# A change to a kernel

A Trainium2 kernel in raw Bass. Each change is traced through the code before it is run; then its result is given, and at the end why.

## The inputs

The reference program's inputs, by name, type and shape:

~~~text
x: float32 [32, 128, 512]
ctx_512: float32 [32, 128, 128]
g_xattn: float32 [1]
g_ffn: float32 [1]
L0_ffn_Wr: float32 [512, 7]
L0_ffn_br: float32 [7]
L0_ffn_gate_bias: float32 [7]
L0_ffn_Wup: float32 [7, 512, 512]
L0_ffn_bup: float32 [7, 512]
L0_ffn_Wgate: float32 [7, 512, 512]
L0_ffn_bgate: float32 [7, 512]
L0_ffn_Wdown: float32 [7, 512, 512]
L0_ffn_bdown: float32 [7, 512]
L0_ffn_Wsu: float32 [512, 512]
L0_ffn_bsu: float32 [512]
L0_ffn_Wsg: float32 [512, 512]
L0_ffn_bsg: float32 [512]
L0_ffn_Wsd: float32 [512, 512]
L0_ffn_bsd: float32 [512]
~~~

## The kernel

This version passes the check below. Parts that the changes do not touch are left out, as marked.

~~~python
import concourse.bass as bass
from concourse import mybir
from contextlib import ExitStack
import numpy as np
F32 = mybir.dt.float32
F16 = mybir.dt.float16
I32 = mybir.dt.int32
ALU = mybir.AluOpType
ACT = mybir.ActivationFunctionType
AX = mybir.AxisListType
P = 128
NB = 32
HID = 512
KT = HID // P
CTX = 128
NH = 32
NKV = 8
D = HID // NH
UNITS = 4
HPU = NH // UNITS
BLK = NH // 2
E_R = 7
E_ALL = 8
TT = 256
EPS = 1e-5
WS = 64.0
BIG = 3.0e38
STRIP = 2 * D
VW = STRIP
HPG = NH // NKV
SLOT_TILES = NB * P * 2 // TT + E_R - 1
SH_TILES = NB * P // TT
SH_A = SH_TILES // 2
N_TILES = SLOT_TILES + SH_TILES
SH_B0 = SH_A + SLOT_TILES
R_COLS = SLOT_TILES * TT // P
EARLY = NB * SH_A // SH_TILES
HOT_TILES = SH_A - 4
MID = NB * P // 2
XC = 8
ROOTS = (0, 1)
def need(eng, sem, value):
    if isinstance(value, int) and value <= 0:
        return
    eng.wait_ge(sem, value)
def program(nc, a, out):
    ctx = ExitStack()
    phase = ExitStack()
    with ctx:
        def sb(name, shape, dt, where=ctx):
            return where.enter_context(nc.sbuf_tensor(name, shape, dt))
        def sem(name):
            return ctx.enter_context(nc.semaphore(name))
        wsc = nc.dram_tensor("wsc", (E_ALL * KT, 3, P, 2 * HID), F16, kind="Internal").ap()
        xnd = nc.dram_tensor("xnd", (NB * P, 2 * HID), F16, kind="Internal").ap()
        ysl = nc.dram_tensor("ysl", (SH_B0 * TT, HID), F32, kind="Internal").ap()
        X = sb("X", [P, NB, HID], F32)
        id16 = sb("id16", [P, P], F16)
        id32 = sb("id32", [P, P], F32)
        tri = sb("tri", [P, P], F16)
        one16 = sb("one16", [P, P], F16)
# ... lines 62 to 65 left out
        ln = sb("ln", [P, 6, NB], F32)
# ... lines 67 to 113 left out
        def sa(name, shape, dt):
            return sb(name, shape, dt, phase)
        C = sa("C", [P, NB, NKV * D], F32)
        qx = sa("qx", [P, 2, HPG, NKV, STRIP], F32)
        qT = sa("qT", [P, 4, 2, HPG, P], F32)
        kT = sa("kT", [P, 4, 2, P], F32)
        negm = sa("negm", [P, 2, BLK], F32)
        negT = sa("negT", [BLK, 2, P], F32)
        Pt = sa("Pt", [P, UNITS, HPU, P], F32)
        Va = sa("Va", [P, 4, NKV, VW], F32)
        oT = sa("oT", [P, 2, HID], F32)
        rec = sa("rec", [P, 2, NH // 2], F32)
        att = sa("att", [P, 2, HID], F32)
        wst = sa("wst", [P, 2, 3, HID], F32)
# ... lines 128 to 140 left out
        PS = [ctx.enter_context(nc.psum_tensor(f"PS{i}", [P, 2, 512], F32)) for i in range(4)]
        S = {}
        for n in ("const_in wr_in id_ready vone tanh_done var1 std1 ln1_ready chain chainp "
                  "xq_ready tk_done tq0_done tq1_done kT_ready qT0_ready qT1_ready "
                  "va_ready oT_ready otr_done m_done max_done negx_done negT_ready t_done exp_done pv_done att_ready x1_ready rec_done st2_ready "
                  "w64_ready whi_ready wlo_ready "
                  "var2 std2 ln2_ready x2n_ready x2h_ready x2l_ready t2_done x2T_ready gate_done wrs_ready wrh_ready "
# ... lines 148 to 151 left out
        neg_in = [sem(f"neg_in{j}") for j in range(2)]
        x_in = [sem(f"x_in{c}") for c in range(XC)]
        c_in = [sem(f"c_in{c}") for c in range(2)]
        w_in = [sem(f"w_in{j}") for j in range(2)]
# ... lines 156 to 168 left out
        Mb, Tb = PS[0], PS[1]
        Rb = PS[2]
        Ob = PS[3]
        Rb16 = [Rb[:, j, :].bitcast(F16).rearrange("p (n c) -> p n c", c=P) for j in range(2)]
        Rb32 = [Rb[:, j, :].rearrange("p (n c) -> p n c", c=P) for j in range(2)]
        AT = Ob[:, 0, :]
        Obv = Ob[:, 1, :].rearrange("p (h c) -> p h c", c=VW)
        Obt = Ob[:, 1, :].rearrange("p (c h d) -> p c h d", c=4, h=4)
        NT = Ob[0:BLK, 1, 0:P]
        LG = PS[0][:, 0, 0:NB * 8].rearrange("p (b e) -> p b e", e=8)
        def over_batches(eng, body):
            body(0, 0, 0)
            body(0, 1, 1)
            with eng.Fori(0, (NB - 4) // 4) as i:
                for k in range(4):
                    body(2 * i + 1 + k // 2, k % 2, (k + 2) % 4)
            body(NB // 2 - 1, 0, NB % 4 + 2)
            body(NB // 2 - 1, 1, NB % 4 + 3)
        def follow(half, par, quad, n):
            b = par + n
            if isinstance(half, int) and 2 * half + b >= NB:
                return None
            return half + b // 2, b % 2, (quad + n) % 4
        def number(half, par):
            return 2 * half + par
# ... lines 194 to 197 left out
        def tokens(half, shared=None):
# ... lines 199 to 216 left out
        def _(sp):
            def load_w(b, par):
                sp.dma_start(wst[:, par, :, :], a["wall"][b]).then_inc(w_in[par], 16)
# ... lines 220 to 222 left out
            def load_rows(cs):
                for c in cs:
                    sp.dma_start(X[:, c * n:(c + 1) * n, :], xv[:, c * n:(c + 1) * n, :]).then_inc(x_in[c], 16)
# ... lines 226 to 232 left out
            sp.dma_start(gbb[:, :], a["gbias"].unsqueeze(0).to_broadcast([P, E_R])).then_inc(S["const_in"], 16)
            sp.dma_start(wr32[:, :, :], a["wr"].rearrange("(k p) e -> p k e", p=P)).then_inc(S["wr_in"], 16)
            load_rows([1, 2, 3])
            def neg_rows(half, par, quad, pair):
                sp.wait_ge(S["negT_ready"], 2 * number(half, par) + pair + 1)
                sp.dma_start(qT[D::STRIP, quad, pair, :, :], negT[:, pair, :]).then_inc(neg_in[pair], 16)
            def store_w(half, par, last):
                b = number(half, par)
                sp.wait_ge(S["wlo_ready"], b + 1)
                sp.dma_start(wsc[bass.ds(b, 1)].rearrange("o l p r -> (o p) l r"),
                             whl[:, par, :, :, :].rearrange("p l h c -> p l (h c)")).then_inc(w_out[par], 16)
                if not last:
                    load_w(b + 2, par)
            neg_rows(0, 0, 0, 0)
            load_rows([4, 5])
            sp.dma_start(C[:, n:NB, :], ctxv[:, n:NB, :]).then_inc(c_in[1], 16)
            neg_rows(0, 0, 0, 1)
            def body(half, par, quad):
                nx = follow(half, par, quad, 1)
                start = isinstance(half, int) and number(half, par) == 0
                if start:
                    load_rows([6, 7])
                if nx is not None:
                    neg_rows(*nx, 0)
                if not start:
                    pv = (half - 1, 1) if par == 0 else (half, 0)
                    store_w(*pv, nx is None)
                if nx is not None:
                    neg_rows(*nx, 1)
            over_batches(sp, body)
            def expert(i):
                return sp.value_load(etab[0:1, bass.ds(i, 1)], min_val=0, max_val=E_ALL - 1)
# ... lines 265 to 374 left out
        def _(g):
# ... lines 376 to 387 left out
            g.affine_select(out=tri[:, :], in_=one16[:, :], compare_op=ALU.is_gt, fill=0.0, base=0,
                            pattern=[[1, P]], channel_multiplier=-1).then_inc(S["id_ready"], 1)
            for par in range(2):
                g.memset(qx[:, par, :, :, D:STRIP], 0.0).then_inc(S["vone"], 1)
            g.memset(Va[:, :, :, :], 0.0).then_inc(S["vone"], 1)
            g.wait_ge(S["vone"], 3)
            g.memset(Va[:, :, :, D:D + 1], 1.0).then_inc(S["vone"], 1)
# ... lines 395 to 400 left out
            def values(half, par, quad):
                b = 2 * half + par
                need(g, S["pv_done"], 2 * (b - 3))
                g.tensor_copy(Va[:, quad, :, 0:D], C[:, bass.ds(b, 1), :].rearrange("p o (h d) -> p (o h) d", d=D)).then_inc(S["va_ready"], 1)
            def residual(half, par):
                b = 2 * half + par
                g.wait_ge(S["att_ready"], 2 * b + 2)
                xv = X[:, bass.ds(b, 1), :].rearrange("p o c -> p (o c)")
                g.tensor_tensor(xv, xv, att[:, par, :], ALU.add).then_inc(S["x1_ready"], 1)
            def weights64(half, par):
                g.wait_ge(w_in[par], 16 * (half + 1))
                if not isinstance(half, int):
                    g.nop(nofuse=True)
                g.tensor_scalar(wst[:, par, :, :], wst[:, par, :, :], WS, None, ALU.mult).then_inc(S["w64_ready"], 1)
            def weights_lo(half, par):
                b = 2 * half + par
                g.wait_ge(S["whi_ready"], b + 1)
                g.tensor_tensor(whl[:, par, :, 1, :], wst[:, par, :, :], whl[:, par, :, 0, :], ALU.subtract).then_inc(S["wlo_ready"], 1)
            g.wait_ge(c_in[0], 16)
            values(0, 0, 0)
            values(0, 1, 1)
            def body(half, par, quad):
                start = isinstance(half, int) and number(half, par) == 0
                pv = (half - 1, 1) if par == 0 else (half, 0)
                after = follow(half, par, quad, 2)
                if after is not None:
                    values(*after)
                if not start:
                    weights_lo(*pv)
                weights64(half, par)
                if not start:
                    residual(*pv)
                if isinstance(half, int) and number(half, par) == 1:
                    g.wait_ge(c_in[1], 16)
# ... lines 435 to 478 left out
        def _(act):
# ... lines 480 to 482 left out
            def root1(n, bs):
                act.wait_ge(S["var1"], n)
                act.activation(ln[:, 2, bs], mv1[:, bs, 1], ACT.Sqrt, bias=eps[:, 0:1]).then_inc(S["std1"], 1)
            root1(1, slice(0, NB // XC))
            act.wait_ge(S["ln1_ready"], 1)
            def queries(half, par):
                b = 2 * half + par
                need(act, S["tq1_done"], b - 1)
                act.activation(qx[:, par, :, :, 0:D].rearrange("p m k d -> p k m d"),
                               X[:, bass.ds(b, 1), :].rearrange("p o (k m d) -> p (o k) m d", m=HPG, d=D),
                               ACT.Identity, bias=ln[:, 1, bass.ds(b, 1)], scale=ln[:, 0, bass.ds(b, 1)]).then_inc(S["xq_ready"], 1)
            def evac_q0(half, par, quad):
                b = 2 * half + par
                act.wait_ge(S["tq0_done"], b + 1)
                act.activation(qT[:, quad, 0, :, :], Rb32[1], ACT.Copy).then_inc(S["qT0_ready"], 1)
            def exps(half, par, u):
                n = UNITS * (2 * half + par) + u
                need(act, S["pv_done"], 2 * (2 * half + par) + u // 2 - 1)
                for odd in range(2):
                    act.wait_ge(S["t_done"], 2 * n + odd + 1)
                    act.activation(Pt[:, u, odd * 4:odd * 4 + 4, :].rearrange("p h s -> p (h s)"), Tb[:, odd, :], ACT.Exp,
                                   scale=float(D) ** -0.5).then_inc(S["exp_done"], 1)
            def evac_o(half, par, hf):
                b = 2 * half + par
                act.wait_ge(S["pv_done"], 2 * b + hf + 1)
                need(act, S["otr_done"], 2 * b + hf - 1)
                act.activation(oT[:, hf, :], AT, ACT.Copy).then_inc(S["oT_ready"], 1)
            def weights_hi(half, par):
                b = 2 * half + par
                act.wait_ge(S["w64_ready"], b + 1)
                if not (isinstance(b, int) and b < 2):
                    act.wait_ge(w_out[par], 16 * half)
                act.activation(whl[:, par, :, 0, :], wst[:, par, :, :], ACT.Copy).then_inc(S["whi_ready"], 1)
            queries(0, 0)
            queries(0, 1)
            evac_q0(0, 0, 0)
            evac_q0(0, 1, 1)
            act.wait_ge(S["wrs_ready"], 1)
            act.activation(wrs[:, 0, :, :], wr32[:, :, :], ACT.Copy).then_inc(S["wrh_ready"], 1)
            def body(half, par, quad):
                after = follow(half, par, quad, 2)
                start = isinstance(half, int) and number(half, par) == 0
                if after is not None:
                    queries(*after[:2])
                exps(half, par, 0)
                if isinstance(half, int) and (half, par) == ROOTS:
                    root1(2, slice(NB // XC, NB))
                    act.wait_ge(S["ln1_ready"], 2)
                exps(half, par, 1)
                if not start:
                    evac_o(*((half - 1, 1) if par == 0 else (half, 0)), 1)
                if after is not None:
                    evac_q0(*after)
                exps(half, par, 2)
                weights_hi(half, par)
                exps(half, par, 3)
                evac_o(half, par, 0)
# ... lines 540 to 599 left out
        def _(v):
# ... lines 601 to 638 left out
                    v.wait_ge(S["ln1_ready"], 2)
                    v.wait_ge(S["wrh_ready"], 1)
                    v.tensor_tensor(wrs[:, 1, :, :], wr32[:, :, :], wrs[:, 0, :, :], ALU.subtract).then_inc(S["wrs_ready"], 1)
            def evac_k(half, par, quad):
                b = 2 * half + par
                v.wait_ge(S["tk_done"], b + 1)
                v.tensor_copy(kT[:, quad, :, :], Rb32[0][:, 0:2, :]).then_inc(S["kT_ready"], 1)
            def evac_q1(half, par, quad):
                b = 2 * half + par
                v.wait_ge(S["tq1_done"], b + 1)
                v.tensor_copy(qT[:, quad, 1, :, :], Rb32[0]).then_inc(S["qT1_ready"], 1)
            def maxes(half, par, u):
                b = number(half, par)
                if u % 2 == 0:
                    need(v, S["negx_done"], 2 * b - 1 + u // 2)
                for odd in range(2):
                    v.wait_ge(S["m_done"], 2 * (UNITS * b + u) + odd + 1)
                    s = u % 2 * 2 + odd
                    v.tensor_reduce(negm[:, u // 2, s * HPG:(s + 1) * HPG], Mb[:, odd, :].rearrange("p (j t) -> p j t", t=CTX),
                                    AX.X, ALU.max, negate=True).then_inc(S["max_done"], 1)
            def evac_neg(half, par, pair):
                b = number(half, par)
                v.wait_ge(S["negx_done"], 2 * b + pair + 1)
                need(v, neg_in[pair], 16 * b)
                v.tensor_copy(negT[:, pair, :], NT).then_inc(S["negT_ready"], 1)
            def normalise(half, par, hf):
                b = 2 * half + par
                v.wait_ge(S["otr_done"], 2 * b + hf + 1)
                v.reciprocal(rec[:, hf, :], Obv[:, :, D]).then_inc(S["rec_done"], 1)
                v.wait_ge(S["rec_done"], 2 * b + hf + 1)
                need(v, S["x1_ready"], b - 1)
                v.scalar_tensor_tensor(out=att[:, par, hf * 256:(hf + 1) * 256].rearrange("p (h d) -> p h d", d=D), in0=Obv[:, :, 0:D],
                                       scalar=tg[:, 0:1], in1=rec[:, hf, :].unsqueeze(2).to_broadcast([P, NH // 2, D]),
                                       op0=ALU.mult, op1=ALU.mult).then_inc(S["att_ready"], 1)
            def stats2(half, par):
                b = 2 * half + par
                v.wait_ge(S["x1_ready"], b + 1)
                v.bn_stats(st2[:, bass.ds(b, 1), :].rearrange("p o c -> p (o c)"),
                           X[:, bass.ds(b, 1), :].rearrange("p o c -> p (o c)")).then_inc(S["st2_ready"], 1)
            v.wait_ge(S["wr_in"], 16)
            v.tensor_scalar(wr32[:, :, :], wr32[:, :, :], WS, None, ALU.mult).then_inc(S["wrs_ready"], 1)
            evac_k(0, 0, 0)
            evac_q1(0, 0, 0)
            maxes(0, 0, 0)
            maxes(0, 0, 1)
            evac_neg(0, 0, 0)
            evac_k(0, 1, 1)
            maxes(0, 0, 2)
            maxes(0, 0, 3)
            evac_neg(0, 0, 1)
            maxes(0, 1, 0)
            evac_q1(0, 1, 1)
            def body(half, par, quad):
                nx = follow(half, par, quad, 1)
                after = follow(half, par, quad, 2)
                pv = (half - 1, 1) if par == 0 else (half, 0)
                start = isinstance(half, int) and number(half, par) == 0
                if nx is not None:
                    maxes(*nx[:2], 1)
                if not start:
                    normalise(*pv, 0)
                if after is not None:
                    evac_k(*after)
                if isinstance(half, int) and number(half, par) < 2:
                    late_stats1(number(half, par))
                if nx is not None:
                    maxes(*nx[:2], 2)
                    evac_neg(*nx[:2], 0)
                if not (isinstance(half, int) and number(half, par) < 2):
                    stats2(half - 1, par)
                if nx is not None:
                    maxes(*nx[:2], 3)
                if not start:
                    normalise(*pv, 1)
                if after is not None:
                    maxes(*after[:2], 0)
                if nx is not None:
                    evac_neg(*nx[:2], 1)
                if after is not None:
                    evac_q1(*after)
            over_batches(v, body)
            def stats_to(n, bs):
                v.wait_ge(S["st2_ready"], bs.stop)
                for b in range(bs.start, bs.stop):
                    ins = v.bn_aggr(mv2[:, b, :], st2[:, b, :])
                ins.then_inc(S["var2"], 1)
                v.wait_ge(S["std2"], n)
                v.wait_ge(S["var2"], n)
                rstd(mv2, ln2, bs).then_inc(S["ln2_ready"], 1)
                v.wait_ge(S["ln2_ready"], n)
# ... lines 729 to 747 left out
            def four(i, last):
                for k in range(4):
                    if not (last and k > 0):
                        norm2(4 * i + k + 3, (k + 3) % 4)
                    evac_x2(4 * i + k, k)
# ... lines 753 to 783 left out
            def place():
                v.wait_ge(S["rt_exp"], 1)
                v.wait_ge(S["rt_cnt"], 2)
                CNT = PS[2][:, 1, 0:NB * 8].rearrange("p (b e) -> p b e", e=8)
                RNK = PS[2][:, 0, 0:NB * 8].rearrange("p (b e) -> p b e", e=8)
# ... lines 789 to 951 left out
        def _(pe):
            pe.wait_ge(S["id_ready"], 4)
            pe.wait_ge(S["vone"], 4)
            def tr_k(half, par, quad):
                b = 2 * half + par
                pe.wait_ge(S["va_ready"], b + 1)
                need(pe, S["qT1_ready"], b)
                for g in range(2):
                    ins = pe.transpose(Rb32[0][:, g, :], Va[:, quad, 4 * g:4 * g + 4, :].rearrange("p k d -> p (k d)"), id32[:, :])
                ins.then_inc(S["tk_done"], 1)
            def tr_q(half, par, g):
                b = 2 * half + par
                if g == 0:
                    pe.wait_ge(S["xq_ready"], b + 1)
                    need(pe, S["qT0_ready"], b)
                else:
                    pe.wait_ge(S["kT_ready"], b + 1)
                for m in range(HPG):
                    ins = pe.transpose(Rb32[1 - g][:, m, :], qx[:, par, m, 4 * g:4 * g + 4, :].rearrange("p k d -> p (k d)"), id32[:, :])
                ins.then_inc(S["tq1_done"] if g else S["tq0_done"], 1)
            def strip(u, odd, rows):
                s = u % 2 * 2 + odd
                return slice(STRIP * s, STRIP * s + rows)
            def scores_max(half, par, quad, u):
                b = number(half, par)
                pe.wait_ge(S["kT_ready"], b + 1)
                pe.wait_ge(S["qT1_ready"] if u // 2 else S["qT0_ready"], b + 1)
                for odd in range(2):
                    need(pe, S["max_done"], 2 * (UNITS * b + u) + odd - 1)
                for m in range(HPG):
                    for odd in range(2):
                        rows = strip(u, odd, D)
                        ins = pe.matmul(Mb[:, odd, m * P:(m + 1) * P], qT[rows, quad, u // 2, m, :], kT[rows, quad, u // 2, :],
                                        start=True, stop=True)
                        if m == HPG - 1:
                            ins.then_inc(S["m_done"], 1)
            def scores_T(half, par, quad, u):
                b = number(half, par)
                pe.wait_ge(neg_in[u // 2], 16 * (b + 1))
                for odd in range(2):
                    need(pe, S["exp_done"], 2 * (UNITS * b + u) + odd - 1)
                    rows = strip(u, odd, D + 1)
                    pe.matmul(Tb[:, odd, :], kT[rows, quad, u // 2, :], qT[rows, quad, u // 2, :, :].rearrange("p m c -> p (m c)"),
                              start=True, stop=True).then_inc(S["t_done"], 1)
            def outputs(half, par, quad, hf):
                b = 2 * half + par
                pe.wait_ge(S["exp_done"], 2 * (UNITS * b + 2 * hf + 2))
                need(pe, S["oT_ready"], 2 * b + hf)
                for c in range(4):
                    u, odd = 2 * hf + c // 2, c % 2
                    heads = Pt[:, u, odd * HPG:(odd + 1) * HPG, :].rearrange("p m s -> p (m s)")
                    ins = pe.matmul(AT[VW * c:VW * (c + 1), :], Va[:, quad, 4 * hf + c, :], heads, start=True, stop=True)
                ins.then_inc(S["pv_done"], 1)
            def tr_o(half, par, hf):
                b = 2 * half + par
                pe.wait_ge(S["oT_ready"], 2 * b + hf + 1)
                before = 2 * b + 4 + hf
                pe.wait_ge(S["negT_ready"], min(before, 2 * NB) if isinstance(b, int) else before)
                need(pe, S["att_ready"], 2 * b + hf)
                for m in range(HPG):
                    ins = pe.transpose(Obt[:, :, m, :], oT[:, hf, m * P:(m + 1) * P], id32[:, :])
                ins.then_inc(S["otr_done"], 1)
            def tr_neg(half, par, pair):
                b = number(half, par)
                pe.wait_ge(S["max_done"], 2 * (UNITS * b + 2 * pair + 2))
                need(pe, S["negT_ready"], 2 * b + pair)
                need(pe, S["att_ready"], 2 * b - 3 + pair)
                pe.transpose(NT, negm[:, pair, :], id32[:, :]).then_inc(S["negx_done"], 1)
            tr_k(0, 0, 0)
            tr_q(0, 0, 0)
            tr_q(0, 0, 1)
            scores_max(0, 0, 0, 0)
            scores_max(0, 0, 0, 1)
            tr_neg(0, 0, 0)
            tr_k(0, 1, 1)
            tr_q(0, 1, 0)
            scores_max(0, 0, 0, 2)
            scores_max(0, 0, 0, 3)
            tr_neg(0, 0, 1)
            scores_max(0, 1, 1, 0)
            tr_q(0, 1, 1)
            def body(half, par, quad):
                nx = follow(half, par, quad, 1)
                after = follow(half, par, quad, 2)
                start = isinstance(half, int) and number(half, par) == 0
                pv = (*((half - 1, 1) if par == 0 else (half, 0)), (quad - 1) % 4)
                scores_T(half, par, quad, 0)
                if nx is not None:
                    scores_max(*nx, 1)
                if not start:
                    tr_o(*pv[:2], 0)
                if after is not None:
                    tr_k(*after)
                if not start:
                    outputs(*pv, 1)
                scores_T(half, par, quad, 1)
                if nx is not None:
                    scores_max(*nx, 2)
                    tr_neg(*nx[:2], 0)
                if after is not None:
                    tr_q(*after[:2], 0)
                scores_T(half, par, quad, 2)
                if nx is not None:
                    scores_max(*nx, 3)
                if not start:
                    tr_o(*pv[:2], 1)
                outputs(half, par, quad, 0)
                scores_T(half, par, quad, 3)
                if after is not None:
                    scores_max(*after, 0)
                if nx is not None:
                    tr_neg(*nx[:2], 1)
                if after is not None:
                    tr_q(*after[:2], 1)
            over_batches(pe, body)
            tr_o(NB // 2 - 1, 1, 0)
            outputs(NB // 2 - 1, 1, NB % 4 + 3, 1)
            tr_o(NB // 2 - 1, 1, 1)
            def tr_x2(b, k):
                pe.wait_ge(S["x2l_ready"], b + 1)
                need(pe, S["x2T_ready"], b - 1)
                for n in range(2 * KT):
                    ins = pe.transpose(Rb16[k % 2][:, n, :], xhl[:, k, n // KT, (n % KT) * P:(n % KT + 1) * P], id16[:, :])
                ins.then_inc(S["t2_done"], 1)
# ... lines 1076 to 1079 left out
                    ins = pe.matmul(PS[0][:, 0, bass.ds(b * 8, E_R)], xhT[:, k % 2, xh * KT + kt, :], wrs[:, wh, kt, :],
                                    start=(n == 0), stop=(n == len(terms) - 1))
                ins.then_inc(S["gate_done"], 1)
            pe.wait_ge(S["qT1_ready"], NB)
            pe.wait_ge(S["qT0_ready"], NB)
            pe.wait_ge(S["wrs_ready"], 2)
            pe.wait_ge(S["max_done"], 2 * UNITS * NB)
            tr_x2(0, 0)
            def four(i, last):
                for k in range(4):
                    if not (last and k == 3):
                        tr_x2(4 * i + k + 1, (k + 1) % 4)
                    gates(4 * i + k, k)
            four(0, False)
            with pe.Fori(1, NB // 4 - 1) as i:
                four(i, False)
            four(NB // 4 - 1, True)
            pe.wait_ge(S["exp_done"], 2 * UNITS * NB)
            pe.wait_ge(S["att_ready"], 2 * NB)
            def ranks():
                pe.wait_ge(S["rt_mask"], 1)
                pe.wait_ge(S["x2T_ready"], NB)
                mv = msum[:, :, :].rearrange("p b e -> p (b e)")
                pe.matmul(PS[2][:, 0, 0:NB * 8], tri[:, :], mv, start=True, stop=True).then_inc(S["rt_cnt"], 1)
                pe.matmul(PS[2][:, 1, 0:NB * 8], one16[:, :], mv, start=True, stop=True).then_inc(S["rt_cnt"], 1)
# ... lines 1105 to 1112 left out
            TERMS = [(w, x, k) for w, x in ((0, 0), (0, 1), (1, 0)) for k in range(KT)]
# ... lines 1114 to 1168 left out
def kernel(x, ctx_512, g_xattn, g_ffn, L0_ffn_Wr, L0_ffn_br, L0_ffn_gate_bias, L0_ffn_Wup, L0_ffn_bup, L0_ffn_Wgate,
# ... lines 1170 to 1185 left out
    for name, value in given.items():
        v = np.ascontiguousarray(value)
        arrays[f"in_{name}"] = v
        args[name] = nc.dram_tensor(f"in_{name}", v.shape, _mybir.dt.from_np(v.dtype), kind="ExternalInput").ap()
    out = nc.dram_tensor("out_0", (NB, P, HID), _mybir.dt.float32, kind="ExternalOutput").ap()
# ... lines 1191 to 1194 left out
~~~

## The check

Each version is built for the chip and then run in the instruction-level simulator with its race detector on. The run must end, and the outputs must be finite and agree with the reference within bounds. A version can fail by a data race, a semaphore race, a deadlock, NaN or inf, wrong values, a read of memory that it has not written, or a refusal by the build. The simulator fills memory that was never written with NaN and refuses most reads of bytes that still belong to an earlier tile. The race detector takes semaphore waits and drains, with what follows from them, as order. Queue order serves between TensorE's matmuls and transposes, except in the row-tile case below; on another engine it does not order a compute instruction's write after an earlier compute instruction's read, whatever the distance. It also counts as data races, when nothing orders them, two engines on one PSUM bank and 32-partition quadrant, reads included; two matmuls from different row tiles of one tiling mode into one bank and quadrant; and two Pool instructions in which different Q7 cores both read or both write the same 16 partitions, the cores being counted from each operand's start partition. A wait on an engine's compute instruction covers its earlier compute instructions. Most reads of SBUF or PSUM bytes last written under another tensor's name are refused, padding included.

## Change 1, to the kernel above

~~~diff
--- before.py
+++ after.py
@@ -114,11 +114,14 @@
         def sa(name, shape, dt):
             return sb(name, shape, dt, phase)
         C = sa("C", [P, NB, NKV * D], F32)
-        qx = sa("qx", [P, 2, HPG, NKV, STRIP], F32)
-        qT = sa("qT", [P, 4, 2, HPG, P], F32)
-        kT = sa("kT", [P, 4, 2, P], F32)
-        negm = sa("negm", [P, 2, BLK], F32)
-        negT = sa("negT", [BLK, 2, P], F32)
+        xn32 = sa("xn32", [P, 2, HID], F32)
+        qx = sa("qx", [P, 2, HPG, NKV, 2, D], F16)
+        kx = sa("kx", [P, 2, 2, NKV, 2, D], F16)
+        qT = sa("qT", [P, 4, 2, HPG, P], F16)
+        kT = sa("kT", [P, 4, 2, 2, P], F16)
+        negm = sa("negm", [P, 2, BLK], F16)
+        negT = sa("negT", [BLK, 2, P], F16)
+        negR = sa("negR", [P, 2, 2, HPG, P], F16)
         Pt = sa("Pt", [P, UNITS, HPU, P], F32)
         Va = sa("Va", [P, 4, NKV, VW], F32)
         oT = sa("oT", [P, 2, HID], F32)
@@ -141,7 +144,7 @@
         PS = [ctx.enter_context(nc.psum_tensor(f"PS{i}", [P, 2, 512], F32)) for i in range(4)]
         S = {}
         for n in ("const_in wr_in id_ready vone tanh_done var1 std1 ln1_ready chain chainp "
-                  "xq_ready tk_done tq0_done tq1_done kT_ready qT0_ready qT1_ready "
+                  "xn_ready kh_ready qh_ready k_split q_split tk_done tq_done kT_ready qT_ready "
                   "va_ready oT_ready otr_done m_done max_done negx_done negT_ready t_done exp_done pv_done att_ready x1_ready rec_done st2_ready "
                   "w64_ready whi_ready wlo_ready "
                   "var2 std2 ln2_ready x2n_ready x2h_ready x2l_ready t2_done x2T_ready gate_done wrs_ready wrh_ready "
@@ -170,11 +173,12 @@
         Rb = PS[2]
         Ob = PS[3]
         Rb16 = [Rb[:, j, :].bitcast(F16).rearrange("p (n c) -> p n c", c=P) for j in range(2)]
-        Rb32 = [Rb[:, j, :].rearrange("p (n c) -> p n c", c=P) for j in range(2)]
         AT = Ob[:, 0, :]
         Obv = Ob[:, 1, :].rearrange("p (h c) -> p h c", c=VW)
         Obt = Ob[:, 1, :].rearrange("p (c h d) -> p c h d", c=4, h=4)
-        NT = Ob[0:BLK, 1, 0:P]
+        Rk = Rb16[0][:, 0:4, :].rearrange("p (w g) c -> p w g c", w=2)
+        Rq = Rb16[1].rearrange("p (g m) c -> p g m c", g=2)
+        NT = Rb16[0][0:BLK, 4, :]
         LG = PS[0][:, 0, 0:NB * 8].rearrange("p (b e) -> p b e", e=8)
         def over_batches(eng, body):
             body(0, 0, 0)
@@ -233,9 +237,9 @@
             sp.dma_start(gbb[:, :], a["gbias"].unsqueeze(0).to_broadcast([P, E_R])).then_inc(S["const_in"], 16)
             sp.dma_start(wr32[:, :, :], a["wr"].rearrange("(k p) e -> p k e", p=P)).then_inc(S["wr_in"], 16)
             load_rows([1, 2, 3])
-            def neg_rows(half, par, quad, pair):
+            def neg_rows(half, par, pair):
                 sp.wait_ge(S["negT_ready"], 2 * number(half, par) + pair + 1)
-                sp.dma_start(qT[D::STRIP, quad, pair, :, :], negT[:, pair, :]).then_inc(neg_in[pair], 16)
+                sp.dma_start(negR[0::STRIP, par, pair, :, :], negT[:, pair, :]).then_inc(neg_in[pair], 16)
             def store_w(half, par, last):
                 b = number(half, par)
                 sp.wait_ge(S["wlo_ready"], b + 1)
@@ -243,22 +247,22 @@
                              whl[:, par, :, :, :].rearrange("p l h c -> p l (h c)")).then_inc(w_out[par], 16)
                 if not last:
                     load_w(b + 2, par)
-            neg_rows(0, 0, 0, 0)
+            neg_rows(0, 0, 0)
             load_rows([4, 5])
             sp.dma_start(C[:, n:NB, :], ctxv[:, n:NB, :]).then_inc(c_in[1], 16)
-            neg_rows(0, 0, 0, 1)
+            neg_rows(0, 0, 1)
             def body(half, par, quad):
                 nx = follow(half, par, quad, 1)
                 start = isinstance(half, int) and number(half, par) == 0
                 if start:
                     load_rows([6, 7])
                 if nx is not None:
-                    neg_rows(*nx, 0)
+                    neg_rows(*nx[:2], 0)
                 if not start:
                     pv = (half - 1, 1) if par == 0 else (half, 0)
                     store_w(*pv, nx is None)
                 if nx is not None:
-                    neg_rows(*nx, 1)
+                    neg_rows(*nx[:2], 1)
             over_batches(sp, body)
             def expert(i):
                 return sp.value_load(etab[0:1, bass.ds(i, 1)], min_val=0, max_val=E_ALL - 1)
@@ -388,7 +392,7 @@
             g.affine_select(out=tri[:, :], in_=one16[:, :], compare_op=ALU.is_gt, fill=0.0, base=0,
                             pattern=[[1, P]], channel_multiplier=-1).then_inc(S["id_ready"], 1)
             for par in range(2):
-                g.memset(qx[:, par, :, :, D:STRIP], 0.0).then_inc(S["vone"], 1)
+                g.memset(kx[:, par, 1, :, 1, :], 0.0).then_inc(S["vone"], 1)
             g.memset(Va[:, :, :, :], 0.0).then_inc(S["vone"], 1)
             g.wait_ge(S["vone"], 3)
             g.memset(Va[:, :, :, D:D + 1], 1.0).then_inc(S["vone"], 1)
@@ -402,16 +406,24 @@
                 b = 2 * half + par
                 need(g, S["pv_done"], 2 * (b - 3))
                 g.tensor_copy(Va[:, quad, :, 0:D], C[:, bass.ds(b, 1), :].rearrange("p o (h d) -> p (o h) d", d=D)).then_inc(S["va_ready"], 1)
+            def split_kq(half, par):
+                b = 2 * half + par
+                cv = C[:, bass.ds(b, 1), :].rearrange("p o (h d) -> p (o h) d", d=D)
+                need(g, S["tk_done"], b - 1)
+                g.wait_ge(S["kh_ready"], b + 1)
+                if not isinstance(half, int):
+                    g.nop(nofuse=True)
+                g.tensor_tensor(kx[:, par, 1, :, 0, :], cv, kx[:, par, 0, :, 0, :], ALU.subtract).then_inc(S["k_split"], 1)
+                g.wait_ge(S["qh_ready"], b + 1)
+                g.wait_ge(S["xn_ready"], b + 1)
+                xv = xn32[:, par, :].rearrange("p (k m d) -> p k m d", m=HPG, d=D)
+                g.tensor_tensor(qx[:, par, :, :, 1, :].rearrange("p m k d -> p k m d"), xv,
+                                qx[:, par, :, :, 0, :].rearrange("p m k d -> p k m d"), ALU.subtract).then_inc(S["q_split"], 1)
             def residual(half, par):
                 b = 2 * half + par
                 g.wait_ge(S["att_ready"], 2 * b + 2)
                 xv = X[:, bass.ds(b, 1), :].rearrange("p o c -> p (o c)")
                 g.tensor_tensor(xv, xv, att[:, par, :], ALU.add).then_inc(S["x1_ready"], 1)
-            def weights64(half, par):
-                g.wait_ge(w_in[par], 16 * (half + 1))
-                if not isinstance(half, int):
-                    g.nop(nofuse=True)
-                g.tensor_scalar(wst[:, par, :, :], wst[:, par, :, :], WS, None, ALU.mult).then_inc(S["w64_ready"], 1)
             def weights_lo(half, par):
                 b = 2 * half + par
                 g.wait_ge(S["whi_ready"], b + 1)
@@ -419,16 +431,17 @@
             g.wait_ge(c_in[0], 16)
             values(0, 0, 0)
             values(0, 1, 1)
+            split_kq(0, 0)
+            split_kq(0, 1)
             def body(half, par, quad):
                 start = isinstance(half, int) and number(half, par) == 0
                 pv = (half - 1, 1) if par == 0 else (half, 0)
                 after = follow(half, par, quad, 2)
                 if after is not None:
                     values(*after)
+                    split_kq(*after[:2])
                 if not start:
                     weights_lo(*pv)
-                weights64(half, par)
-                if not start:
                     residual(*pv)
                 if isinstance(half, int) and number(half, par) == 1:
                     g.wait_ge(c_in[1], 16)
@@ -485,23 +498,25 @@
                 act.activation(ln[:, 2, bs], mv1[:, bs, 1], ACT.Sqrt, bias=eps[:, 0:1]).then_inc(S["std1"], 1)
             root1(1, slice(0, NB // XC))
             act.wait_ge(S["ln1_ready"], 1)
-            def queries(half, par):
-                b = 2 * half + par
-                need(act, S["tq1_done"], b - 1)
-                act.activation(qx[:, par, :, :, 0:D].rearrange("p m k d -> p k m d"),
+            def high(half, par):
+                b = 2 * half + par
+                need(act, S["tk_done"], b - 1)
+                cv = C[:, bass.ds(b, 1), :].rearrange("p o (h d) -> p (o h) d", d=D)
+                act.activation(kx[:, par, 0, :, :, :], cv.unsqueeze(2).to_broadcast([P, NKV, 2, D]), ACT.Copy).then_inc(S["kh_ready"], 1)
+                need(act, S["tq_done"], b - 1)
+                act.activation(qx[:, par, :, :, 0, :].rearrange("p m k d -> p k m d"),
                                X[:, bass.ds(b, 1), :].rearrange("p o (k m d) -> p (o k) m d", m=HPG, d=D),
-                               ACT.Identity, bias=ln[:, 1, bass.ds(b, 1)], scale=ln[:, 0, bass.ds(b, 1)]).then_inc(S["xq_ready"], 1)
-            def evac_q0(half, par, quad):
-                b = 2 * half + par
-                act.wait_ge(S["tq0_done"], b + 1)
-                act.activation(qT[:, quad, 0, :, :], Rb32[1], ACT.Copy).then_inc(S["qT0_ready"], 1)
+                               ACT.Identity, bias=ln[:, 1, bass.ds(b, 1)], scale=ln[:, 0, bass.ds(b, 1)]).then_inc(S["qh_ready"], 1)
+            def evac_q(half, par, quad):
+                b = 2 * half + par
+                act.wait_ge(S["tq_done"], b + 1)
+                act.activation(qT[:, quad, :, :, :], Rq, ACT.Copy).then_inc(S["qT_ready"], 1)
             def exps(half, par, u):
                 n = UNITS * (2 * half + par) + u
                 need(act, S["pv_done"], 2 * (2 * half + par) + u // 2 - 1)
-                for odd in range(2):
-                    act.wait_ge(S["t_done"], 2 * n + odd + 1)
-                    act.activation(Pt[:, u, odd * 4:odd * 4 + 4, :].rearrange("p h s -> p (h s)"), Tb[:, odd, :], ACT.Exp,
-                                   scale=float(D) ** -0.5).then_inc(S["exp_done"], 1)
+                act.wait_ge(S["t_done"], n + 1)
+                act.activation(Pt[:, u, :, :].rearrange("p h s -> p (h s)"), Tb[:, :, :].rearrange("p o c -> p (o c)"), ACT.Exp,
+                               scale=float(D) ** -0.5).then_inc(S["exp_done"], 1)
             def evac_o(half, par, hf):
                 b = 2 * half + par
                 act.wait_ge(S["pv_done"], 2 * b + hf + 1)
@@ -513,26 +528,29 @@
                 if not (isinstance(b, int) and b < 2):
                     act.wait_ge(w_out[par], 16 * half)
                 act.activation(whl[:, par, :, 0, :], wst[:, par, :, :], ACT.Copy).then_inc(S["whi_ready"], 1)
-            queries(0, 0)
-            queries(0, 1)
-            evac_q0(0, 0, 0)
-            evac_q0(0, 1, 1)
+            act.wait_ge(S["vone"], 4)
+            act.wait_ge(c_in[0], 16)
+            high(0, 0)
+            high(0, 1)
+            evac_q(0, 0, 0)
+            evac_q(0, 1, 1)
             act.wait_ge(S["wrs_ready"], 1)
             act.activation(wrs[:, 0, :, :], wr32[:, :, :], ACT.Copy).then_inc(S["wrh_ready"], 1)
             def body(half, par, quad):
                 after = follow(half, par, quad, 2)
                 start = isinstance(half, int) and number(half, par) == 0
-                if after is not None:
-                    queries(*after[:2])
                 exps(half, par, 0)
                 if isinstance(half, int) and (half, par) == ROOTS:
                     root1(2, slice(NB // XC, NB))
                     act.wait_ge(S["ln1_ready"], 2)
+                    act.wait_ge(c_in[1], 16)
+                if after is not None:
+                    high(*after[:2])
                 exps(half, par, 1)
                 if not start:
                     evac_o(*((half - 1, 1) if par == 0 else (half, 0)), 1)
                 if after is not None:
-                    evac_q0(*after)
+                    evac_q(*after)
                 exps(half, par, 2)
                 weights_hi(half, par)
                 exps(half, par, 3)
@@ -639,23 +657,22 @@
                     v.wait_ge(S["ln1_ready"], 2)
                     v.wait_ge(S["wrh_ready"], 1)
                     v.tensor_tensor(wrs[:, 1, :, :], wr32[:, :, :], wrs[:, 0, :, :], ALU.subtract).then_inc(S["wrs_ready"], 1)
+            def norm1(half, par):
+                b = 2 * half + par
+                need(v, S["q_split"], b - 1)
+                v.tensor_scalar(xn32[:, par, :], X[:, bass.ds(b, 1), :].rearrange("p o c -> p (o c)"), ln[:, 0, bass.ds(b, 1)],
+                                ln[:, 1, bass.ds(b, 1)], ALU.mult, ALU.add).then_inc(S["xn_ready"], 1)
             def evac_k(half, par, quad):
                 b = 2 * half + par
                 v.wait_ge(S["tk_done"], b + 1)
-                v.tensor_copy(kT[:, quad, :, :], Rb32[0][:, 0:2, :]).then_inc(S["kT_ready"], 1)
-            def evac_q1(half, par, quad):
-                b = 2 * half + par
-                v.wait_ge(S["tq1_done"], b + 1)
-                v.tensor_copy(qT[:, quad, 1, :, :], Rb32[0]).then_inc(S["qT1_ready"], 1)
+                v.tensor_copy(kT[:, quad, :, :, :], Rk).then_inc(S["kT_ready"], 1)
             def maxes(half, par, u):
                 b = number(half, par)
                 if u % 2 == 0:
                     need(v, S["negx_done"], 2 * b - 1 + u // 2)
-                for odd in range(2):
-                    v.wait_ge(S["m_done"], 2 * (UNITS * b + u) + odd + 1)
-                    s = u % 2 * 2 + odd
-                    v.tensor_reduce(negm[:, u // 2, s * HPG:(s + 1) * HPG], Mb[:, odd, :].rearrange("p (j t) -> p j t", t=CTX),
-                                    AX.X, ALU.max, negate=True).then_inc(S["max_done"], 1)
+                v.wait_ge(S["m_done"], UNITS * b + u + 1)
+                v.tensor_reduce(negm[:, u // 2, u % 2 * 8:u % 2 * 8 + 8], Mb[:, :, :].rearrange("p o (m t) -> p (o m) t", t=CTX),
+                                AX.X, ALU.max, negate=True).then_inc(S["max_done"], 1)
             def evac_neg(half, par, pair):
                 b = number(half, par)
                 v.wait_ge(S["negx_done"], 2 * b + pair + 1)
@@ -675,24 +692,29 @@
                 v.wait_ge(S["x1_ready"], b + 1)
                 v.bn_stats(st2[:, bass.ds(b, 1), :].rearrange("p o c -> p (o c)"),
                            X[:, bass.ds(b, 1), :].rearrange("p o c -> p (o c)")).then_inc(S["st2_ready"], 1)
+            def weights64(half, par):
+                v.wait_ge(w_in[par], 16 * (half + 1))
+                v.tensor_scalar(wst[:, par, :, :], wst[:, par, :, :], WS, None, ALU.mult).then_inc(S["w64_ready"], 1)
+            norm1(0, 0)
+            norm1(0, 1)
             v.wait_ge(S["wr_in"], 16)
             v.tensor_scalar(wr32[:, :, :], wr32[:, :, :], WS, None, ALU.mult).then_inc(S["wrs_ready"], 1)
             evac_k(0, 0, 0)
-            evac_q1(0, 0, 0)
+            evac_k(0, 1, 1)
             maxes(0, 0, 0)
             maxes(0, 0, 1)
             evac_neg(0, 0, 0)
-            evac_k(0, 1, 1)
             maxes(0, 0, 2)
             maxes(0, 0, 3)
             evac_neg(0, 0, 1)
             maxes(0, 1, 0)
-            evac_q1(0, 1, 1)
             def body(half, par, quad):
                 nx = follow(half, par, quad, 1)
                 after = follow(half, par, quad, 2)
                 pv = (half - 1, 1) if par == 0 else (half, 0)
                 start = isinstance(half, int) and number(half, par) == 0
+                if after is not None:
+                    norm1(*after[:2])
                 if nx is not None:
                     maxes(*nx[:2], 1)
                 if not start:
@@ -703,19 +725,18 @@
                     late_stats1(number(half, par))
                 if nx is not None:
                     maxes(*nx[:2], 2)
-                    evac_neg(*nx[:2], 0)
-                if not (isinstance(half, int) and number(half, par) < 2):
-                    stats2(half - 1, par)
+                weights64(half, par)
                 if nx is not None:
                     maxes(*nx[:2], 3)
+                    evac_neg(*nx[:2], 0)
                 if not start:
                     normalise(*pv, 1)
                 if after is not None:
                     maxes(*after[:2], 0)
+                if not (isinstance(half, int) and number(half, par) < 2):
+                    stats2(half - 1, par)
                 if nx is not None:
                     evac_neg(*nx[:2], 1)
-                if after is not None:
-                    evac_q1(*after)
             over_batches(v, body)
             def stats_to(n, bs):
                 v.wait_ge(S["st2_ready"], bs.stop)
@@ -952,50 +973,56 @@
         def _(pe):
             pe.wait_ge(S["id_ready"], 4)
             pe.wait_ge(S["vone"], 4)
-            def tr_k(half, par, quad):
-                b = 2 * half + par
-                pe.wait_ge(S["va_ready"], b + 1)
-                need(pe, S["qT1_ready"], b)
+            def tr_k(half, par):
+                b = 2 * half + par
+                pe.wait_ge(S["k_split"], b + 1)
+                need(pe, S["kT_ready"], b)
+                need(pe, S["negT_ready"], 2 * b - 2)
+                for w in range(2):
+                    for g in range(2):
+                        ins = pe.transpose(Rk[:, w, g, :], kx[:, par, w, 4 * g:4 * g + 4, :, :].rearrange("p k r d -> p (k r d)"), id16[:, :])
+                ins.then_inc(S["tk_done"], 1)
+            def tr_q(half, par):
+                b = 2 * half + par
+                pe.wait_ge(S["q_split"], b + 1)
+                need(pe, S["qT_ready"], b)
                 for g in range(2):
-                    ins = pe.transpose(Rb32[0][:, g, :], Va[:, quad, 4 * g:4 * g + 4, :].rearrange("p k d -> p (k d)"), id32[:, :])
-                ins.then_inc(S["tk_done"], 1)
-            def tr_q(half, par, g):
-                b = 2 * half + par
-                if g == 0:
-                    pe.wait_ge(S["xq_ready"], b + 1)
-                    need(pe, S["qT0_ready"], b)
-                else:
-                    pe.wait_ge(S["kT_ready"], b + 1)
-                for m in range(HPG):
-                    ins = pe.transpose(Rb32[1 - g][:, m, :], qx[:, par, m, 4 * g:4 * g + 4, :].rearrange("p k d -> p (k d)"), id32[:, :])
-                ins.then_inc(S["tq1_done"] if g else S["tq0_done"], 1)
+                    for m in range(HPG):
+                        ins = pe.transpose(Rq[:, g, m, :], qx[:, par, m, 4 * g:4 * g + 4, :, :].rearrange("p k r d -> p (k r d)"), id16[:, :])
+                ins.then_inc(S["tq_done"], 1)
             def strip(u, odd, rows):
                 s = u % 2 * 2 + odd
                 return slice(STRIP * s, STRIP * s + rows)
             def scores_max(half, par, quad, u):
                 b = number(half, par)
                 pe.wait_ge(S["kT_ready"], b + 1)
-                pe.wait_ge(S["qT1_ready"] if u // 2 else S["qT0_ready"], b + 1)
-                for odd in range(2):
-                    need(pe, S["max_done"], 2 * (UNITS * b + u) + odd - 1)
+                pe.wait_ge(S["qT_ready"], b + 1)
+                need(pe, S["max_done"], UNITS * b + u)
                 for m in range(HPG):
-                    for odd in range(2):
-                        rows = strip(u, odd, D)
-                        ins = pe.matmul(Mb[:, odd, m * P:(m + 1) * P], qT[rows, quad, u // 2, m, :], kT[rows, quad, u // 2, :],
-                                        start=True, stop=True)
-                        if m == HPG - 1:
-                            ins.then_inc(S["m_done"], 1)
+                    for w, rows in ((0, STRIP), (1, D)):
+                        for odd in range(2):
+                            part = strip(u, odd, rows)
+                            ins = pe.matmul(Mb[:, odd, m * P:(m + 1) * P], qT[part, quad, u // 2, m, :], kT[part, quad, w, u // 2, :],
+                                            start=w == 0, stop=w == 1)
+                ins.then_inc(S["m_done"], 1)
             def scores_T(half, par, quad, u):
                 b = number(half, par)
                 pe.wait_ge(neg_in[u // 2], 16 * (b + 1))
+                need(pe, S["exp_done"], UNITS * b + u)
+                for w, rows in ((0, STRIP), (1, D)):
+                    for odd in range(2):
+                        part = strip(u, odd, rows)
+                        pe.matmul(Tb[:, odd, :], kT[part, quad, w, u // 2, :], qT[part, quad, u // 2, :, :].rearrange("p m c -> p (m c)"),
+                                  start=w == 0, stop=False)
                 for odd in range(2):
-                    need(pe, S["exp_done"], 2 * (UNITS * b + u) + odd - 1)
-                    rows = strip(u, odd, D + 1)
-                    pe.matmul(Tb[:, odd, :], kT[rows, quad, u // 2, :], qT[rows, quad, u // 2, :, :].rearrange("p m c -> p (m c)"),
-                              start=True, stop=True).then_inc(S["t_done"], 1)
+                    part = strip(u, odd, 1)
+                    ins = pe.matmul(Tb[:, odd, :], one16[part, :], negR[part, par, u // 2, :, :].rearrange("p m c -> p (m c)"),
+                                    start=False, stop=True)
+                ins.then_inc(S["t_done"], 1)
             def outputs(half, par, quad, hf):
                 b = 2 * half + par
-                pe.wait_ge(S["exp_done"], 2 * (UNITS * b + 2 * hf + 2))
+                pe.wait_ge(S["exp_done"], UNITS * b + 2 * hf + 2)
+                pe.wait_ge(S["va_ready"], b + 1)
                 need(pe, S["oT_ready"], 2 * b + hf)
                 for c in range(4):
                     u, odd = 2 * hf + c // 2, c % 2
@@ -1005,31 +1032,24 @@
             def tr_o(half, par, hf):
                 b = 2 * half + par
                 pe.wait_ge(S["oT_ready"], 2 * b + hf + 1)
-                before = 2 * b + 4 + hf
-                pe.wait_ge(S["negT_ready"], min(before, 2 * NB) if isinstance(b, int) else before)
                 need(pe, S["att_ready"], 2 * b + hf)
                 for m in range(HPG):
                     ins = pe.transpose(Obt[:, :, m, :], oT[:, hf, m * P:(m + 1) * P], id32[:, :])
                 ins.then_inc(S["otr_done"], 1)
             def tr_neg(half, par, pair):
                 b = number(half, par)
-                pe.wait_ge(S["max_done"], 2 * (UNITS * b + 2 * pair + 2))
+                pe.wait_ge(S["max_done"], UNITS * b + 2 * pair + 2)
                 need(pe, S["negT_ready"], 2 * b + pair)
-                need(pe, S["att_ready"], 2 * b - 3 + pair)
-                pe.transpose(NT, negm[:, pair, :], id32[:, :]).then_inc(S["negx_done"], 1)
-            tr_k(0, 0, 0)
-            tr_q(0, 0, 0)
-            tr_q(0, 0, 1)
-            scores_max(0, 0, 0, 0)
-            scores_max(0, 0, 0, 1)
-            tr_neg(0, 0, 0)
-            tr_k(0, 1, 1)
-            tr_q(0, 1, 0)
-            scores_max(0, 0, 0, 2)
-            scores_max(0, 0, 0, 3)
-            tr_neg(0, 0, 1)
+                pe.wait_ge(S["kT_ready"], min(b + 2, NB) if isinstance(b, int) else b + 2)
+                pe.transpose(NT, negm[:, pair, :], id16[:, :]).then_inc(S["negx_done"], 1)
+            for par in range(2):
+                tr_k(0, par)
+                tr_q(0, par)
+            for u in range(4):
+                scores_max(0, 0, 0, u)
+                if u % 2 == 1:
+                    tr_neg(0, 0, u // 2)
             scores_max(0, 1, 1, 0)
-            tr_q(0, 1, 1)
             def body(half, par, quad):
                 nx = follow(half, par, quad, 1)
                 after = follow(half, par, quad, 2)
@@ -1041,28 +1061,26 @@
                 if not start:
                     tr_o(*pv[:2], 0)
                 if after is not None:
-                    tr_k(*after)
-                if not start:
-                    outputs(*pv, 1)
+                    tr_k(*after[:2])
                 scores_T(half, par, quad, 1)
                 if nx is not None:
                     scores_max(*nx, 2)
-                    tr_neg(*nx[:2], 0)
+                if not start:
+                    outputs(*pv, 1)
                 if after is not None:
-                    tr_q(*after[:2], 0)
+                    tr_q(*after[:2])
                 scores_T(half, par, quad, 2)
                 if nx is not None:
                     scores_max(*nx, 3)
+                    tr_neg(*nx[:2], 0)
                 if not start:
                     tr_o(*pv[:2], 1)
-                outputs(half, par, quad, 0)
                 scores_T(half, par, quad, 3)
                 if after is not None:
                     scores_max(*after, 0)
                 if nx is not None:
                     tr_neg(*nx[:2], 1)
-                if after is not None:
-                    tr_q(*after[:2], 1)
+                outputs(half, par, quad, 0)
             over_batches(pe, body)
             tr_o(NB // 2 - 1, 1, 0)
             outputs(NB // 2 - 1, 1, NB % 4 + 3, 1)
@@ -1080,10 +1098,11 @@
                     ins = pe.matmul(PS[0][:, 0, bass.ds(b * 8, E_R)], xhT[:, k % 2, xh * KT + kt, :], wrs[:, wh, kt, :],
                                     start=(n == 0), stop=(n == len(terms) - 1))
                 ins.then_inc(S["gate_done"], 1)
-            pe.wait_ge(S["qT1_ready"], NB)
-            pe.wait_ge(S["qT0_ready"], NB)
+            pe.wait_ge(S["kT_ready"], NB)
+            pe.wait_ge(S["qT_ready"], NB)
+            pe.wait_ge(S["negT_ready"], 2 * NB)
             pe.wait_ge(S["wrs_ready"], 2)
-            pe.wait_ge(S["max_done"], 2 * UNITS * NB)
+            pe.wait_ge(S["max_done"], UNITS * NB)
             tr_x2(0, 0)
             def four(i, last):
                 for k in range(4):
@@ -1094,7 +1113,7 @@
             with pe.Fori(1, NB // 4 - 1) as i:
                 four(i, False)
             four(NB // 4 - 1, True)
-            pe.wait_ge(S["exp_done"], 2 * UNITS * NB)
+            pe.wait_ge(S["exp_done"], UNITS * NB)
             pe.wait_ge(S["att_ready"], 2 * NB)
             def ranks():
                 pe.wait_ge(S["rt_mask"], 1)
~~~

### Trace

1. The diff in order.
- Buffers: `xn32`, `kx` and `negR` are added, and `qx`, `qT`, `kT`, `negm` and `negT` become F16.
- Semaphores: `xn_ready kh_ready qh_ready k_split q_split tq_done qT_ready` replace the per-group query ones.
- PSUM views: `Rk` and `NT` lie in PS[2] bank 0, `Rq` in PS[2] bank 1.
- SP: `neg_rows` writes `negR[0::STRIP, par, pair]`.
- Pool: the memset moves to `kx`; `split_kq` is added; `weights64` leaves.
- ACT: `high` replaces `queries` and runs after `exps(.,0)` and the `ROOTS` block; `evac_q` takes both groups; `exps` is one instruction per unit.
- DVE: `norm1` and `weights64` are added; `maxes` is one reduce; `evac_neg` and `stats2` move.
- PE: `tr_k`/`tr_q` read `kx`/`qx`; scores are split sums; `tr_neg` waits on `kT_ready`; `outputs` moves; the tail waits change.

2. Memory written before it is read. `kx[:, par, 0]` is filled for both r by `high`, through the broadcast `cv.unsqueeze(2)`. For w=1, `split_kq` writes r=0 and the memset writes r=1. `qx` r=0 comes from `high`, r=1 from `split_kq`. The matmul reads only the first row of each strip of `negR`, and `0::STRIP` writes partitions 0, 32, 64 and 96: four rows of 4x128, which equal the 16x128 of `negT`. ACT waits `vone` 4 before its first write to `kx`. No unwritten byte is visible.

3. Row tiles and accumulation. For u=0, odd=0 the three matmuls into `Tb[:, 0, :]` use partitions 0:32, 0:16 and 0:1, all row group 0; odd=1 uses group 1 and the other bank. In `scores_max` each m finishes w=0 and w=1 before the next m's `start`, which clears bits of the bank but no data, as the Trainium skill's PSUM page states. Switching u changes row groups in one bank, but `need(pe, S["max_done"], UNITS * b + u)` and `exp_done` put a full evacuation between. These sums hold.

4. Does PS[2] bank 0 collide between `Rk` and `NT`? `tr_k(b)` runs in body b-2 and needs `kT_ready` b and `negT_ready` 2b-2; the last `tr_neg` before it was (b-2, 1), whose evacuation is number 2b-2. `tr_neg(b', 0)` waits `kT_ready` b'+2, covering the evacuation of `tr_k(b'+1)`, the last one issued; pair 1 also waits `negT_ready` 2b'+1. For b'=30 the wait is 32, for 31 it is min(33, 32)=32. The bank is handed over in turn.

5. Reuse of `negR[par, pair]`: the DMA for b+2 waits `negT_ready` 2(b+2)+pair+1, which needs `tr_neg(b+2, pair)`, issued on PE in body b+1 after every `scores_T` of body b. MATMULs complete in program order, as the TensorE page says. `xn32` is released by `q_split` b-1, `kx` by `tk_done` b-1 and `qx` by `tq_done` b-1, the right counts for two buffers.

6. Now the new chain across engines. A batch's keys go ACT `high` -> Pool `split_kq` -> PE `tr_k` -> DVE `evac_k`. Before, `tr_k` needed only `va_ready` from Pool, so `evac_k` did not depend on ACT's new-batch work. Is the new dependence consistent with each queue's order?

Body 0, after=2: ACT runs `exps(0,0,0)` and then `high(2)` with no root block. Pool runs `values(2)` and `split_kq(2)`, which needs `kh_ready` 3, `qh_ready` 3 and `xn_ready` 3; DVE's `norm1(2)` is first in its body. `tr_k(2)` sees `k_split` 3, and `evac_k(2)` sees `tk_done` 3. This trip runs.

7. Body 1, after=3, with (half, par) = (0, 1) = `ROOTS`. ACT order is now `exps(0, 1, 0)`; `root1(2, ...)`, which waits `var1` 2; `act.wait_ge(S["ln1_ready"], 2)`; the `c_in[1]` wait; and only then `high(0+1, 1)`, batch 3, giving `kh_ready` 4. Previously `queries(*after[:2])` stood ahead of this block.

DVE order in body 1 is `norm1(3)`, `maxes(2, 1)`, `normalise(0, 0)`, `evac_k(3)`, and after that `late_stats1(1)`. `evac_k(3)` executes `v.wait_ge(S["tk_done"], 4)`.

PE `tr_k(3)` waits `k_split` 4. Pool's `split_kq(3)` waits `kh_ready` 4. That comes from ACT's `high(3)`, which stands behind `ln1_ready` 2.

8. Who raises `ln1_ready` to 2? The producing line is among the partly omitted `late_stats1`, `stats1` and `rstd`. The printed tail of `late_stats1` contains `v.wait_ge(S["ln1_ready"], 2)`, and the parallel printed `stats_to` raises `ln2_ready` by `rstd(...)` on DVE after waiting for `std2`, followed by `v.wait_ge(S["ln2_ready"], n)`. So `ln1_ready` 2 is a DVE increment in `late_stats1` if the two follow the same form.

Could it come already from `late_stats1(0)`, in body 0? The second `std1` is raised only by `root1(2)`, in ACT body 1 after `exps(1, 0)`. That exp needs `scores_T(1, 0)`, which waits `neg_in[0]` 32, from `evac_neg(1, 0)`, placed after `late_stats1(0)` in DVE body 0. Waiting there for the second root would have hung the passing version, where this order is the same. So the second rstd, on DVE, belongs to `late_stats1(1)`, behind `evac_k(3)`.

9. The cycle with numbers: DVE holds at `tk_done` 4 (value 3); PE at `k_split` 4 (value 3); Pool at `kh_ready` 4 (value 3); ACT at `ln1_ready` 2 (value 1), or already at `var1` 2; and `ln1_ready` 2 is behind DVE's wait. DVE runs its queue in order, so `late_stats1(1)` cannot pass. Nothing on SP raises any of the four values. The cycle does not depend on timing.

10. Remaining places. `weights64(b)` on DVE precedes ACT's `weights_hi(b)`, and neither waits for a later one. `outputs(b, 0)` closes PE body b before `exps(b+1, 0)` needs `pv_done` 2b+1. `outputs(b-1, 1)` precedes `scores_T(b, 2)`, while `evac_o(b-1, 1)` precedes `exps(b, 2)`. `tr_o(b, hf)` keeps `att_ready` 2b+hf, and `NT` no longer shares its bank, so the dropped waits are not missed.

11. Weighing: the memory, bank and accumulation questions closed. The one fault is the four-engine cycle in body 1, met on every schedule before most batches run. The only unprinted link is the DVE production of `ln1_ready` 2, which the printed wait and `stats_to` support. The forecast is a hang.

Verdict before the run: it deadlocks (chance of passing: 5 in 100).

### Result

The version deadlocked.

~~~text
DeadlockException: Deadlock detected!
simulate(): machine quiescent with 16 timeline(s) still parked — deadlock:
  core 0 I-1451: parked on SemWait { wait: SyncWait { sync_type: semaphore, id: 111, ant_name: Some("kh_ready"), wait_mode: sem_ge_imm, wait_value: Some(4), wait_reg: None }, receive_overhead_ns: 35 }
  core 0 I-1876: parked on SemWait { wait: SyncWait { sync_type: semaphore, id: 105, ant_name: Some("var1"), wait_mode: sem_ge_imm, wait_value: Some(2), wait_reg: None }, receive_overhead_ns: 8 }
  core 0 I-2907: parked on SemWait { wait: SyncWait { sync_type: semaphore, id: 115, ant_name: Some("tk_done"), wait_mode: sem_ge_imm, wait_value: Some(4), wait_reg: None }, receive_overhead_ns: 7 }
[cut]
~~~

## Trying a fix

Step 9 found this cycle. I-1451 is Pool's `kh_ready` 4, I-1876 ACT's `var1` 2 in `root1(2, ...)`, I-2907 DVE's `tk_done` 4 in `evac_k(3)`; the cut hides PE. `high(3)` must precede the root block, needing only first-chunk statistics.

~~~diff
--- before.py
+++ after.py
@@ -541,10 +541,10 @@
                 start = isinstance(half, int) and number(half, par) == 0
                 exps(half, par, 0)
+                if after is not None:
+                    high(*after[:2])
                 if isinstance(half, int) and (half, par) == ROOTS:
                     root1(2, slice(NB // XC, NB))
                     act.wait_ge(S["ln1_ready"], 2)
                     act.wait_ge(c_in[1], 16)
-                if after is not None:
-                    high(*after[:2])
                 exps(half, par, 1)
                 if not start:
~~~

`high(3)` now raises `kh_ready` 4 before ACT waits for `var1` 2, so Pool, PE and `evac_k(3)` proceed to the second statistics. Batch 3 likely lies in the first context chunk, as `values(3)` already assumes, and `high(4)` still follows both waits. Later bodies keep their order. The risk is a fault that the hang hid, in the loop or where left-out code reuses the buffers. Chance of passing: 82 in 100.

The patched version passed the check.

The pass confirms that issuing `high(3)` ahead of the root block cures the cycle; the patched version was not run on a chip. Nothing of the change is given up except that in body 1 `root1(2, ...)` now stands behind `high(3)` and its waits. Ahead of `exps(half, par, 0)`, where `queries` stood, is another place the code shows, untested. The line that sizes the first context chunk is left out. `values(3)` ahead of Pool's `c_in[1]` wait, and the pass with `high(3)` ahead of ACT's, both agree with batch 3 lying in that chunk.

## Why change 1 failed

The rule comes from the code: each engine executes its waits in its own program order, so a wait whose increment lies behind it in a ring of engines never ends. Before the change, `queries` preceded the root block and `tr_k` took keys from `Va`, not ACT's output. A chip would hang too: the Trainium skill's page on hangs lists unsatisfiable semaphore waits (not run on a chip).

The trace in hindsight. The cause was reached; steps 7 to 9 decided it, and of step 9's alternatives for ACT, "already at `var1` 2" is the one reported.

Step 11 names the DVE production of `ln1_ready` 2 as the only unprinted link. For the forecast that link is enough, since ACT cannot pass its `ln1_ready` wait whatever `var1` does. The increment of `var1` to 2, where ACT in fact stopped, is unprinted as well; that it lies behind `evac_k(3)` on DVE is inferred, and the hang and the pass of the patched version agree with it.

Step 8 rested on the left-out `late_stats1`, `stats1` and `rstd`, reasoning from `stats_to` and from what would have hung the passing version. The failing run settles that ACT did not get past `root1(2)` while DVE stood at `evac_k`. The closed questions of steps 2 to 5 and 10 are in line with the pass of the patched version.

To carry over. When a change makes one engine's early work (here `evac_k` on DVE) depend on a new instruction of another engine, check what that instruction is queued behind, and in the one special trip follow each wait ahead of it back to its increment.
